# A change to a kernel

A Trainium2 kernel in Tile. Each change is traced through the code before it is run; then its result is given, and at the end why.

## The inputs

The reference program's inputs, by name, type and shape:

~~~text
x: float32 [8, 256, 256]
ctx_1024: float32 [8, 120, 256]
L0_attn_Wq: float32 [256, 1024]
L0_attn_Wk: float32 [256, 1024]
L0_attn_Wv: float32 [256, 1024]
L0_attn_Wo: float32 [1024, 256]
L0_attn_bo: float32 [256]
L0_xattn_Wq: float32 [256, 256]
L0_xattn_Wk: float32 [256, 256]
L0_xattn_Wv: float32 [256, 256]
L0_xattn_gru_wih: float32 [768, 256]
L0_xattn_gru_whh: float32 [768, 256]
L0_xattn_gru_bih: float32 [768]
L0_xattn_gru_bhh: float32 [768]
L0_xattn_slot_norm_w: float32 [256]
L0_xattn_input_norm_w: float32 [256]
L0_ffn_gate_w: float32 [256, 8]
L0_ffn_gate_b: float32 [8]
L0_ffn_sh_w1: float32 [256, 1024]
L0_ffn_sh_b1: float32 [1024]
L0_ffn_sh_w2: float32 [1024, 256]
L0_ffn_sh_b2: float32 [256]
L0_ffn_ew1: float32 [8, 256, 1024]
L0_ffn_eb1: float32 [8, 1024]
L0_ffn_ew2: float32 [8, 1024, 256]
L0_ffn_eb2: float32 [8, 256]
~~~

## The kernel

This version passes the check below.

~~~python
from contextlib import ExitStack
import concourse.bass as bass
import concourse.tile as tile
from concourse import mybir
from concourse.bass import ds, ts
from concourse.masks import make_identity
from concourse._compat import with_exitstack
F32 = mybir.dt.float32
AF = mybir.ActivationFunctionType
ALU = mybir.AluOpType
AX = mybir.AxisListType
B, S, D = 8, 256, 256
NT = B * S
MC = 120
H, HD = 16, 64
NE, FF = 8, 1024
P = 128
DC = D // P
BLK = 512
NBLK = NT // BLK
NSUB = BLK // P
BPB = BLK // S
NPAIR = H // 2
FC = FF // P
ITERS = 3
LN_EPS = 1e-5
RMS_EPS = 1e-6
ATT_EPS = 1e-6
TOPK_EPS = 1e-9
NEG = -1e9
@with_exitstack
def decoder_kernel(
    ctx: ExitStack,
    tc: tile.TileContext,
    x: bass.AP,
    cx: bass.AP,
    wq: bass.AP,
    wk: bass.AP,
    wv: bass.AP,
    wo: bass.AP,
    xwq: bass.AP,
    xwk: bass.AP,
    xwv: bass.AP,
    wihT: bass.AP,
    whhT: bass.AP,
    gate_w: bass.AP,
    sh_w1: bass.AP,
    sh_w2: bass.AP,
    ew1: bass.AP,
    ew2: bass.AP,
    vecs: bass.AP,
    rows: bass.AP,
    b2: bass.AP,
    out: bass.AP,
):
    nc = tc.nc
    const = ctx.enter_context(tc.tile_pool(name="const", bufs=1))
    act = ctx.enter_context(tc.tile_pool(name="act", bufs=1))
    stat = ctx.enter_context(tc.tile_pool(name="stat", bufs=4))
    wff = ctx.enter_context(tc.tile_pool(name="wff", bufs=2))
    ps_big = ctx.enter_context(tc.tile_pool(name="ps_big", bufs=2, space=bass.MemoryType.PSUM))
    ps_bk = ctx.enter_context(tc.tile_pool(name="ps_bk", bufs=4, space=bass.MemoryType.PSUM))
    def big(name):
        return ps_big.tile([P, 2, 512], F32, tag="big", name=name)
    def bank(name):
        return ps_bk.tile([P, 512], F32, tag="bk", name=name)
    flip = [0]
    def evac(dst, src):
        flip[0] ^= 1
        if flip[0]:
            nc.vector.tensor_copy(dst, src)
        else:
            nc.scalar.copy(dst, src)
    X = [act.tile([P, NSUB, D], F32, tag=f"X{i}", name=f"X{i}") for i in range(NBLK)]
    XT = [act.tile([P, DC, BLK], F32, tag=f"XT{i}", name=f"XT{i}") for i in range(NBLK)]
    def load_x(i):
        nc.sync.dma_start(X[i], x[ts(i, BLK), :].rearrange("(n p) d -> p n d", p=P))
    ident = const.tile([P, P], F32, name="ident")
    make_identity(nc, ident)
    ones = const.tile([P, P], F32, name="ones")
    nc.vector.memset(ones, 1.0)
    eps_ln = const.tile([P, 1], F32, name="eps_ln")
    nc.vector.memset(eps_ln, LN_EPS)
    eps_rms = const.tile([P, 1], F32, name="eps_rms")
    nc.vector.memset(eps_rms, RMS_EPS)
    mask = const.tile([P, 384], F32, name="mask")
    nc.vector.memset(mask, 0.0)
    for c0 in (0, 256):
        nc.gpsimd.affine_select(
            out=mask[:, c0 : c0 + P],
            in_=mask[:, c0 : c0 + P],
            compare_op=ALU.is_ge,
            fill=NEG,
            base=0,
            pattern=[[-1, P]],
            channel_multiplier=1,
        )
    rank = const.tile([P, NE], F32, name="rank")
    nc.gpsimd.iota(
        rank, pattern=[[-1, NE]], base=NE, channel_multiplier=0, allow_small_or_imprecise_dtypes=True
    )
    load_x(0)
    vec_sb = const.tile([P, vecs.shape[1]], F32, name="vec_sb")
    row_sb = const.tile([1, rows.shape[1]], F32, name="row_sb")
    b2_sb = const.tile([NE + 1, D], F32, name="b2_sb")
    gate_sb = const.tile([P, DC, NE], F32, name="gate_sb")
    b1c = vec_sb[:, 0 : (NE + 1) * FC].rearrange("p (e c) -> p e c", c=FC)
    v0 = (NE + 1) * FC
    bih = vec_sb[:, v0 : v0 + 6]
    bhh = vec_sb[:, v0 + 6 : v0 + 12]
    w_slot = vec_sb[:, v0 + 12 : v0 + 14]
    w_inp = vec_sb[:, v0 + 14 : v0 + 16]
    bo_row = row_sb[:, 0:D]
    gb_row = row_sb[:, D : D + NE]
    xwq_sb = const.tile([P, DC, D], F32, name="xwq_sb")
    xwk_sb = const.tile([P, DC, D], F32, name="xwk_sb")
    xwv_sb = const.tile([P, DC, D], F32, name="xwv_sb")
    wih_sb = const.tile([P, DC, 3 * D], F32, name="wih_sb")
    whh_sb = const.tile([P, DC, 3 * D], F32, name="whh_sb")
    def load_stage2():
        for t, w in ((xwk_sb, xwk), (xwq_sb, xwq), (xwv_sb, xwv), (wih_sb, wihT), (whh_sb, whhT), (gate_sb, gate_w)):
            nc.sync.dma_start(t, w.rearrange("(c p) o -> p c o", p=P))
        nc.sync.dma_start(b2_sb, b2)
    def load_expert(e):
        w1, w2 = (sh_w1, sh_w2) if e == NE else (ew1[e], ew2[e])
        w1_sb = wff.tile([P, DC, FF], F32, tag="w1", name=f"w1_{e}")
        w2_sb = wff.tile([P, FC, D], F32, tag="w2", name=f"w2_{e}")
        nc.sync.dma_start(w1_sb, w1.rearrange("(c p) f -> p c f", p=P))
        nc.sync.dma_start(w2_sb, w2.rearrange("(c p) d -> p c d", p=P))
        return w1_sb, w2_sb
    def to_feature_major(i):
        for dc in range(DC):
            pt = bank(f"xt_{i}_{dc}")
            for n in range(NSUB):
                nc.tensor.transpose(pt[:, ts(n, P)], X[i][:, n, ts(dc, P)], ident)
            evac(XT[i][:, dc, :], pt)
    def layernorm(i):
        mv = stat.tile([P, NSUB, 2], F32, tag="mv", name="mv")
        for n in range(NSUB):
            st = stat.tile([P, 6], F32, tag="bnst", name="bnst")
            nc.vector.bn_stats(st, X[i][:, n, :])
            nc.vector.bn_aggr(mv[:, n, :], st)
        rstd = stat.tile([P, NSUB], F32, tag="rstd", name="rstd")
        nc.scalar.activation(rstd, mv[:, :, 1], AF.Sqrt, bias=eps_ln)
        nc.vector.reciprocal(rstd, rstd)
        for n in range(NSUB):
            nc.vector.tensor_scalar(
                X[i][:, n, :], X[i][:, n, :], mv[:, n, 0:1], rstd[:, n : n + 1], ALU.subtract, ALU.mult
            )
    with (
        tc.tile_pool(name="a1", bufs=1) as a1,
        tc.tile_pool(name="a2", bufs=2) as a2,
        tc.tile_pool(name="a4", bufs=4) as a4,
    ):
        wq_sb = a1.tile([P, DC, H * HD], F32, name="wq_sb")
        wk_sb = a1.tile([P, DC, H * HD], F32, name="wk_sb")
        wv_sb = a1.tile([P, DC, H * HD], F32, name="wv_sb")
        wo_sb = a1.tile([P, NPAIR, D], F32, name="wo_sb")
        for t, w in ((wv_sb, wv), (wq_sb, wq), (wk_sb, wk), (wo_sb, wo)):
            nc.sync.dma_start(t, w.rearrange("(c p) o -> p c o", p=P))
        nc.sync.dma_start(row_sb, rows)
        for i in range(1, NBLK):
            load_x(i)
        nc.sync.dma_start(vec_sb, vecs)
        load_stage2()
        for i in range(NBLK):
            to_feature_major(i)
            V = []
            for bi in range(BPB):
                v = a2.tile([P, 2, H * HD], F32, tag="v", name=f"v_{i}_{bi}", bufs=3)
                for j in range(2):
                    pv = big(f"pv_{i}_{bi}_{j}")
                    for hf in range(2):
                        for dc in range(DC):
                            nc.tensor.matmul(
                                pv[:, hf, :],
                                XT[i][:, dc, ts(2 * bi + j, P)],
                                wv_sb[:, dc, ts(hf, 512)],
                                start=dc == 0,
                                stop=dc == DC - 1,
                            )
                    evac(v[:, j, :], pv.rearrange("p a b -> p (a b)"))
                V.append(v)
            OT = [a2.tile([P, NPAIR, S], F32, tag="ot", name=f"ot_{i}_{bi}") for bi in range(BPB)]
            for qd in range(H // 4):
                qT = a2.tile([P, 2, BLK], F32, tag="qT", name=f"qT_{i}_{qd}")
                kT = a2.tile([P, 2, BLK], F32, tag="kT", name=f"kT_{i}_{qd}")
                for t, w in ((qT, wq_sb), (kT, wk_sb)):
                    pq = big(f"pq_{i}_{qd}")
                    for pr in range(2):
                        for dc in range(DC):
                            nc.tensor.matmul(
                                pq[:, pr, :],
                                w[:, dc, ts(2 * qd + pr, P)],
                                XT[i][:, dc, :],
                                start=dc == 0,
                                stop=dc == DC - 1,
                            )
                    if t is qT:
                        nc.scalar.mul(t, pq, HD**-0.5)
                    else:
                        nc.vector.tensor_copy(t, pq)
                for bi in range(BPB):
                    t0 = bi * S
                    sc = a2.tile([P, 4, 384], F32, tag="sc", name=f"sc_{i}_{qd}_{bi}", bufs=3)
                    for pr in range(2):
                        pp = big(f"pp_{i}_{qd}_{bi}_{pr}")
                        for hh in range(2):
                            r = slice(hh * HD, (hh + 1) * HD)
                            nc.tensor.matmul(
                                pp[:, hh, 0:P],
                                qT[r, pr, ds(t0, P)],
                                kT[r, pr, ds(t0, P)],
                                start=True,
                                stop=True,
                            )
                            nc.tensor.matmul(
                                pp[:, hh, P:384],
                                qT[r, pr, ds(t0 + P, P)],
                                kT[r, pr, ds(t0, S)],
                                start=True,
                                stop=True,
                            )
                        nc.vector.tensor_tensor(
                            sc[:, ts(pr, 2), :],
                            pp[:, :, 0:384],
                            mask.unsqueeze(1).to_broadcast([P, 2, 384]),
                            ALU.add,
                        )
                    seg = (slice(0, P), slice(P, 384))
                    nmax = stat.tile([P, 2, 4], F32, tag="nmax", name="nmax")
                    sums = stat.tile([P, 2, 4], F32, tag="sums", name="sums")
                    for t in range(2):
                        nc.vector.tensor_reduce(nmax[:, t, :], sc[:, :, seg[t]], AX.X, ALU.max, negate=True)
                    for h in range(4):
                        for t in range(2):
                            nc.scalar.activation(
                                sc[:, h, seg[t]],
                                sc[:, h, seg[t]],
                                AF.Exp,
                                bias=nmax[:, t, h : h + 1],
                                accum_out=sums[:, t, h : h + 1],
                            )
                    nc.vector.reciprocal(sums, sums)
                    for t in range(2):
                        w = seg[t].stop - seg[t].start
                        nc.gpsimd.tensor_tensor(
                            sc[:, :, seg[t]],
                            sc[:, :, seg[t]],
                            sums[:, t, :].unsqueeze(2).to_broadcast([P, 4, w]),
                            ALU.mult,
                        )
                    po = bank(f"po_{i}_{qd}_{bi}").rearrange("p (a b) -> p a b", b=S)
                    for h in range(4):
                        pt = bank(f"pt_{i}_{qd}_{bi}_{h}")
                        for c in range(3):
                            nc.tensor.transpose(pt[:, ts(c, P)], sc[:, h, ts(c, P)], ident)
                        pT = a4.tile([P, 384], F32, tag="pT", name="pT")
                        evac(pT, pt[:, 0:384])
                        r = slice((h % 2) * HD, (h % 2 + 1) * HD)
                        hc = ts(4 * qd + h, HD)
                        nc.tensor.matmul(
                            po[r, h // 2, 0:S], V[bi][:, 0, hc], pT[:, 0:S], start=True, stop=False
                        )
                        nc.tensor.matmul(
                            po[r, h // 2, P:S], V[bi][:, 1, hc], pT[:, S:384], start=False, stop=True
                        )
                    evac(OT[bi][:, ts(qd, 2), :], po)
            for n2 in range(NSUB // 2):
                py = bank(f"py_{i}_{n2}").rearrange("p (a b) -> p a b", b=D)
                for a in range(2):
                    for pr in range(NPAIR):
                        nc.tensor.matmul(
                            py[:, a, :], OT[n2][:, pr, ts(a, P)], wo_sb[:, pr, :], start=pr == 0, stop=False
                        )
                    nc.tensor.matmul(py[:, a, :], ones[0:1, :], bo_row, start=False, stop=True)
                nc.vector.tensor_tensor(X[i][:, ts(n2, 2), :], py, X[i][:, ts(n2, 2), :], ALU.add)
            layernorm(i)
            to_feature_major(i)
    experts = {NE: load_expert(NE), 0: load_expert(0)}
    with tc.tile_pool(name="b1", bufs=1) as b1, tc.tile_pool(name="b2", bufs=2) as b2p:
        M = b1.tile([P, DC, B, MC], F32, name="M")
        G = b1.tile([MC, B, 3 * D], F32, name="G")
        brz = b1.tile([P, 4], F32, name="brz")
        nc.vector.tensor_tensor(brz, bih[:, 0:4], bhh[:, 0:4], ALU.add)
        with tc.tile_pool(name="bp", bufs=1) as bp:
            c_sb = bp.tile([MC, B, D], F32, name="c_sb")
            nc.sync.dma_start(c_sb, cx.rearrange("b m d -> m b d"))
            csq = bp.tile([MC, B, D], F32, name="csq")
            nc.gpsimd.tensor_tensor(csq, c_sb, c_sb, ALU.mult)
            cr = bp.tile([MC, B], F32, name="cr")
            nc.vector.tensor_reduce(cr, csq, AX.X, ALU.add)
            nc.scalar.activation(cr, cr, AF.Sqrt, bias=eps_rms[:MC], scale=1.0 / D)
            nc.vector.reciprocal(cr, cr)
            nc.gpsimd.tensor_tensor(c_sb, c_sb, cr.unsqueeze(2).to_broadcast([MC, B, D]), ALU.mult)
            pnT = bp.tile([P, DC, B, MC], F32, name="pnT")
            for dc in range(DC):
                for hf in range(2):
                    pt = bank(f"pn_{dc}_{hf}")
                    for k in range(4):
                        nc.tensor.transpose(
                            pt[:, ds(k * MC, MC)], c_sb[:, 4 * hf + k, ts(dc, P)], ident[:MC, :MC]
                        )
                    nc.vector.tensor_scalar(
                        pnT[:, dc, ts(hf, 4), :].rearrange("p b m -> p (b m)"),
                        pt[:, 0 : 4 * MC],
                        w_inp[:, dc : dc + 1],
                        None,
                        ALU.mult,
                    )
            AT = bp.tile([P, DC, D], F32, name="AT")
            C = bp.tile([P, DC, 3 * D], F32, name="C")
            for d in range(DC):
                pa = bank(f"pa_{d}")
                for o in range(DC):
                    nc.tensor.matmul(
                        pa[:, 0:D], xwk_sb[:, o, ts(d, P)], xwq_sb[:, o, :], start=o == 0, stop=o == DC - 1
                    )
                evac(AT[:, d, :], pa[:, 0:D])
                pc = big(f"pc_{d}")
                for hf in range(2):
                    for o in range(DC):
                        nc.tensor.matmul(
                            pc[:, hf, 0:384],
                            xwv_sb[:, o, ts(d, P)],
                            wih_sb[:, o, ts(hf, 384)],
                            start=o == 0,
                            stop=o == DC - 1,
                        )
                evac(C[:, d, :].rearrange("p (a b) -> p a b", a=2), pc[:, :, 0:384])
            for d in range(DC):
                for hf in range(2):
                    pm = bank(f"pm_{d}_{hf}")
                    for o in range(DC):
                        nc.tensor.matmul(
                            pm[:, 0 : 4 * MC],
                            AT[:, o, ts(d, P)],
                            pnT[:, o, ts(hf, 4), :].rearrange("p b m -> p (b m)"),
                            start=o == 0,
                            stop=o == DC - 1,
                        )
                    nc.vector.tensor_scalar(
                        M[:, d, ts(hf, 4), :].rearrange("p b m -> p (b m)"),
                        pm[:, 0 : 4 * MC],
                        w_slot[:, d : d + 1],
                        D**-0.5,
                        ALU.mult,
                        ALU.mult,
                    )
            for b in range(B):
                pg = big(f"pg_{b}")
                for hf in range(2):
                    for o in range(DC):
                        nc.tensor.matmul(
                            pg[:MC, hf, 0:384],
                            pnT[:, o, b, :],
                            C[:, o, ts(hf, 384)],
                            start=o == 0,
                            stop=o == DC - 1,
                        )
                evac(G[:, b, :].rearrange("p (a c) -> p a c", a=2), pg[:MC, :, 0:384])
        def attend(it, i):
            sq = b2p.tile([P, DC, BLK], F32, tag="sq", name=f"sq_{it}_{i}")
            nc.gpsimd.tensor_tensor(sq, XT[i], XT[i], ALU.mult)
            pr = bank(f"pr_{it}_{i}")
            for dc in range(DC):
                nc.tensor.matmul(pr[:MC, :], ones[:, :MC], sq[:, dc, :], start=dc == 0, stop=dc == DC - 1)
            rr = b2p.tile([MC, BLK], F32, tag="rr", name=f"rr_{it}_{i}")
            nc.scalar.activation(rr, pr[:MC, :], AF.Sqrt, bias=eps_rms[:MC], scale=1.0 / D)
            nc.vector.reciprocal(rr, rr)
            pz = bank(f"pz_{it}_{i}")
            for bi in range(BPB):
                for dc in range(DC):
                    nc.tensor.matmul(
                        pz[:MC, ts(bi, S)],
                        M[:, dc, BPB * i + bi, :],
                        XT[i][:, dc, ts(bi, S)],
                        start=dc == 0,
                        stop=dc == DC - 1,
                    )
            at = b2p.tile([MC, BPB, S], F32, tag="at", name=f"at_{it}_{i}", bufs=4)
            atf = at.rearrange("p a b -> p (a b)")
            nc.vector.tensor_tensor(atf, pz[:MC, :], rr, ALU.mult)
            nm = stat.tile([MC, BPB], F32, tag="nm", name="nm")
            sm = stat.tile([MC, BPB], F32, tag="sm", name="sm")
            nc.vector.tensor_reduce(nm, at, AX.X, ALU.max, negate=True)
            for bi in range(BPB):
                nc.scalar.activation(
                    at[:, bi, :], at[:, bi, :], AF.Exp, bias=nm[:, bi : bi + 1], accum_out=sm[:, bi : bi + 1]
                )
            nc.vector.reciprocal(sm, sm)
            nc.gpsimd.tensor_tensor(at, at, sm.unsqueeze(2).to_broadcast([MC, BPB, S]), ALU.mult)
            pd = bank(f"pd_{it}_{i}")
            nc.tensor.matmul(pd[:MC, :], ones[:MC, :MC], atf, start=True, stop=True)
            den = b2p.tile([MC, BLK], F32, tag="rr", name=f"den_{it}_{i}")
            nc.vector.tensor_scalar(den, pd[:MC, :], ATT_EPS, None, ALU.add)
            nc.vector.reciprocal(den, den)
            nc.vector.tensor_tensor(atf, atf, den, ALU.mult)
            return at
        def gru(it, i, at):
            sT = XT[i]
            def gate(g, hidden, given):
                pg = big(f"gate_{it}_{i}_{g}")
                for oc in range(DC):
                    o = ts(DC * g + oc, P)
                    if hidden:
                        for dc in range(DC):
                            nc.tensor.matmul(
                                pg[:, oc, :],
                                whh_sb[:, dc, o],
                                sT[:, dc, :],
                                start=dc == 0,
                                stop=not given and dc == DC - 1,
                            )
                    if given:
                        for bi in range(BPB):
                            nc.tensor.matmul(
                                pg[:, oc, ts(bi, S)],
                                G[:, BPB * i + bi, o],
                                at[:, bi, :],
                                start=not hidden,
                                stop=not hidden or bi == BPB - 1,
                            )
                return pg
            def tmp(tag):
                return b2p.tile([P, DC, BLK], F32, tag=tag, name=f"{tag}_{it}_{i}")
            r, z, n = tmp("r"), tmp("z"), tmp("n")
            p_r = gate(0, True, True)
            for oc in range(DC):
                nc.scalar.activation(r[:, oc, :], p_r[:, oc, :], AF.Sigmoid, bias=brz[:, oc : oc + 1])
            p_h = gate(2, True, False)
            for oc in range(DC):
                nc.vector.scalar_tensor_tensor(
                    n[:, oc, :], p_h[:, oc, :], bhh[:, 4 + oc : 5 + oc], r[:, oc, :], ALU.add, ALU.mult
                )
            p_x = gate(2, False, True)
            nc.vector.tensor_tensor(n, p_x, n, ALU.add)
            p_z = gate(1, True, True)
            for oc in range(DC):
                nc.scalar.activation(z[:, oc, :], p_z[:, oc, :], AF.Sigmoid, bias=brz[:, 2 + oc : 3 + oc])
            for oc in range(DC):
                nc.scalar.activation(n[:, oc, :], n[:, oc, :], AF.Tanh, bias=bih[:, 4 + oc : 5 + oc])
            nc.gpsimd.tensor_tensor(r, sT, n, ALU.subtract)
            nc.gpsimd.tensor_tensor(r, r, z, ALU.mult)
            nc.vector.tensor_tensor(sT, r, n, ALU.add)
        for it in range(ITERS):
            ats = [attend(it, i) for i in range(NBLK)]
            for i in range(NBLK):
                gru(it, i, ats[i])
        for i in range(NBLK):
            for n2 in range(NSUB // 2):
                pt = bank(f"st_{i}_{n2}").rearrange("p (a b) -> p a b", b=D)
                for a in range(2):
                    for dc in range(DC):
                        nc.tensor.transpose(
                            pt[:, a, ts(dc, P)], XT[i][:, dc, ts(2 * n2 + a, P)], ident
                        )
                nc.vector.tensor_tensor(X[i][:, ts(n2, 2), :], pt, X[i][:, ts(n2, 2), :], ALU.add)
            layernorm(i)
            to_feature_major(i)
    with tc.tile_pool(name="f1", bufs=1) as f1, tc.tile_pool(name="f2", bufs=2) as f2:
        W = []
        WT = []
        def route(i):
            shape = [P, NSUB, NE]
            def t(name):
                return f2.tile(shape, F32, tag=name, name=f"{name}_{i}")
            def s(name):
                return f2.tile([P, NSUB], F32, tag=name, name=f"{name}_{i}")
            def wide(a):
                return a.unsqueeze(2).to_broadcast(shape)
            def tt(o, a, b, op):
                nc.vector.tensor_tensor(o, a, b, op)
            pl = bank(f"pl_{i}")[:, 0 : NSUB * NE].rearrange("p (n e) -> p n e", e=NE)
            for n in range(NSUB):
                for dc in range(DC):
                    nc.tensor.matmul(
                        pl[:, n, :], XT[i][:, dc, ts(n, P)], gate_sb[:, dc, :], start=dc == 0, stop=False
                    )
                nc.tensor.matmul(pl[:, n, :], ones[0:1, :], gb_row, start=False, stop=True)
            pb, mx, sm = t("pb"), s("mx"), s("sm")
            nc.vector.tensor_reduce(mx, pl, AX.X, ALU.max)
            tt(pb, pl, wide(mx), ALU.subtract)
            nc.scalar.activation(pb, pb, AF.Exp)
            nc.vector.tensor_reduce(sm, pb, AX.X, ALU.add)
            nc.vector.reciprocal(sm, sm)
            tt(pb, pb, wide(sm), ALU.mult)
            rankb = rank.unsqueeze(1).to_broadcast(shape)
            def best(src, k):
                top, first, hot = s(f"top{k}"), s(f"first{k}"), t(f"hot{k}")
                nc.vector.tensor_reduce(top, src, AX.X, ALU.max)
                tt(hot, src, wide(top), ALU.is_equal)
                tt(hot, hot, rankb, ALU.mult)
                nc.vector.tensor_reduce(first, hot, AX.X, ALU.max)
                tt(hot, hot, wide(first), ALU.is_equal)
                return top, hot
            top1, hot1 = best(pb, 1)
            rest = t("rest")
            nc.vector.scalar_tensor_tensor(rest, hot1, -2.0, pb, ALU.mult, ALU.add)
            top2, hot2 = best(rest, 2)
            den = s("den")
            tt(den, top1, top2, ALU.add)
            nc.vector.tensor_scalar(den, den, TOPK_EPS, None, ALU.add)
            nc.vector.reciprocal(den, den)
            tt(hot1, hot1, hot2, ALU.add)
            tt(hot1, hot1, pb, ALU.mult)
            w = f1.tile([P, NSUB, NE + 1], F32, tag=f"w{i}", name=f"w{i}")
            nc.vector.memset(w, 1.0)
            tt(w[:, :, 0:NE], hot1, wide(den), ALU.mult)
            pw = bank(f"pw_{i}")
            for n in range(NSUB):
                nc.tensor.matmul(pw[: NE + 1, ts(n, P)], w[:, n, :], ident, start=True, stop=True)
            wT = f1.tile([NE + 1, BLK], F32, tag=f"wT{i}", name=f"wT{i}")
            nc.vector.tensor_copy(wT, pw[: NE + 1, :])
            W.append(w)
            WT.append(wT)
        def up(e, i):
            w1_sb = experts[e][0]
            hT = f2.tile([P, FC, BLK], F32, tag="hT", name=f"hT_{e}_{i}")
            for c2 in range(FC // 2):
                ph = big(f"ph_{e}_{i}_{c2}")
                for a in range(2):
                    c = 2 * c2 + a
                    for dc in range(DC):
                        nc.tensor.matmul(
                            ph[:, a, :],
                            w1_sb[:, dc, ts(c, P)],
                            XT[i][:, dc, :],
                            start=dc == 0,
                            stop=dc == DC - 1,
                        )
                    nc.scalar.activation(
                        hT[:, c, :], ph[:, a, :], AF.Gelu_apprx_tanh, bias=b1c[:, e, c : c + 1]
                    )
            return hT
        def down(e, i, hT):
            w2_sb = experts[e][1]
            for n2 in range(NSUB // 2):
                po = bank(f"pf_{e}_{i}_{n2}").rearrange("p (a b) -> p a b", b=D)
                for a in range(2):
                    n = 2 * n2 + a
                    for c in range(FC):
                        nc.tensor.matmul(
                            po[:, a, :],
                            hT[:, c, ts(n, P)],
                            w2_sb[:, c, :],
                            start=c == 0,
                            stop=e != NE and c == FC - 1,
                        )
                    if e == NE:
                        nc.tensor.matmul(po[:, a, :], WT[i][:, ts(n, P)], b2_sb, start=False, stop=True)
                if e == NE:
                    xs = X[i][:, ts(n2, 2), :].rearrange("p a b -> p (a b)")
                    nc.vector.scalar_tensor_tensor(
                        xs, xs, 2.0, po.rearrange("p a b -> p (a b)"), ALU.mult, ALU.add
                    )
                else:
                    for a in range(2):
                        n = 2 * n2 + a
                        nc.vector.scalar_tensor_tensor(
                            X[i][:, n, :], po[:, a, :], W[i][:, n, e : e + 1], X[i][:, n, :], ALU.mult, ALU.add
                        )
            if e == NE - 1:
                layernorm(i)
                nc.sync.dma_start(out[ts(i, BLK), :].rearrange("(n p) d -> p n d", p=P), X[i])
        for i in range(NBLK):
            route(i)
        pending = None
        for e in (NE, *range(NE)):
            if e not in experts:
                experts[e] = load_expert(e)
            for i in range(NBLK):
                hT = up(e, i)
                if pending is not None:
                    down(*pending)
                pending = (e, i, hT)
        down(*pending)
def kernel(**inputs):
    import numpy as _np
    import concourse.bacc as _bacc
    import concourse.tile as _tile
    from concourse import mybir as _mybir
    from concourse.bass_utils import run_bass_kernel_spmd as _run
    a = {k: _np.asarray(v) for k, v in inputs.items()}
    def columns(v):
        return v.reshape(-1, P).T
    b1 = _np.concatenate([a["L0_ffn_eb1"].reshape(-1), a["L0_ffn_sh_b1"]])
    vecs = _np.concatenate(
        [
            columns(v)
            for v in (
                b1,
                a["L0_xattn_gru_bih"],
                a["L0_xattn_gru_bhh"],
                a["L0_xattn_slot_norm_w"],
                a["L0_xattn_input_norm_w"],
            )
        ],
        axis=1,
    )
    rows = _np.concatenate([a["L0_attn_bo"], a["L0_ffn_gate_b"]])[None, :]
    b2 = _np.concatenate([a["L0_ffn_eb2"], a["L0_ffn_sh_b2"][None, :]], axis=0)
    args_np = [
        ("x", a["x"].reshape(NT, D)),
        ("ctx", a["ctx_1024"]),
        ("wq", a["L0_attn_Wq"]),
        ("wk", a["L0_attn_Wk"]),
        ("wv", a["L0_attn_Wv"]),
        ("wo", a["L0_attn_Wo"]),
        ("xwq", a["L0_xattn_Wq"]),
        ("xwk", a["L0_xattn_Wk"]),
        ("xwv", a["L0_xattn_Wv"]),
        ("wihT", a["L0_xattn_gru_wih"].T),
        ("whhT", a["L0_xattn_gru_whh"].T),
        ("gate_w", a["L0_ffn_gate_w"]),
        ("sh_w1", a["L0_ffn_sh_w1"]),
        ("sh_w2", a["L0_ffn_sh_w2"]),
        ("ew1", a["L0_ffn_ew1"]),
        ("ew2", a["L0_ffn_ew2"]),
        ("vecs", vecs),
        ("rows", rows),
        ("b2", b2),
    ]
    nc = _bacc.Bacc("TRN2", target_bir_lowering=False, num_devices=1)
    arrays, args = {}, []
    for name, v in args_np:
        v = _np.ascontiguousarray(v)
        arrays[f"in_{name}_dram"] = v
        args.append(
            nc.dram_tensor(f"in_{name}_dram", v.shape, _mybir.dt.from_np(v.dtype), kind="ExternalInput").ap()
        )
    args.append(nc.dram_tensor("out_0_dram", (NT, D), F32, kind="ExternalOutput").ap())
    with _tile.TileContext(nc) as tc:
        decoder_kernel(tc, *args)
    r = _run(nc, [arrays], core_ids=[0])
    return r.results[0]["out_0_dram"].reshape(B, S, D)
~~~

## The check

Each version is built for the chip and then run in the instruction-level simulator with its race detector on. The run must end, and the outputs must be finite and agree with the reference within bounds. A version can fail by a data race, a semaphore race, a deadlock, NaN or inf, wrong values, a read of memory that it has not written, or a refusal by the build. The simulator fills memory that was never written with NaN and refuses most reads of bytes that still belong to an earlier tile. Tile gives a tile its slot at its first write; tiles of one tag take their slots in the order in which the code first writes them, while other ready work may be reordered; a deadlock over slots is found when the kernel is built.

## Change 1, to the kernel above

~~~diff
--- before.py
+++ after.py
@@ -6,6 +6,7 @@
 from concourse.masks import make_identity
 from concourse._compat import with_exitstack
 F32 = mybir.dt.float32
+I32 = mybir.dt.int32
 AF = mybir.ActivationFunctionType
 ALU = mybir.AluOpType
 AX = mybir.AxisListType
@@ -23,6 +24,9 @@
 NPAIR = H // 2
 FC = FF // P
 ITERS = 3
+RT = 256
+NTILE = (2 * NT + NE * (RT - 1)) // RT
+NSTEP = NT // RT
 LN_EPS = 1e-5
 RMS_EPS = 1e-6
 ATT_EPS = 1e-6
@@ -57,7 +61,6 @@
     const = ctx.enter_context(tc.tile_pool(name="const", bufs=1))
     act = ctx.enter_context(tc.tile_pool(name="act", bufs=1))
     stat = ctx.enter_context(tc.tile_pool(name="stat", bufs=4))
-    wff = ctx.enter_context(tc.tile_pool(name="wff", bufs=2))
     ps_big = ctx.enter_context(tc.tile_pool(name="ps_big", bufs=2, space=bass.MemoryType.PSUM))
     ps_bk = ctx.enter_context(tc.tile_pool(name="ps_bk", bufs=4, space=bass.MemoryType.PSUM))
     def big(name):
@@ -121,12 +124,11 @@
         for t, w in ((xwk_sb, xwk), (xwq_sb, xwq), (xwv_sb, xwv), (wih_sb, wihT), (whh_sb, whhT), (gate_sb, gate_w)):
             nc.sync.dma_start(t, w.rearrange("(c p) o -> p c o", p=P))
         nc.sync.dma_start(b2_sb, b2)
-    def load_expert(e):
-        w1, w2 = (sh_w1, sh_w2) if e == NE else (ew1[e], ew2[e])
-        w1_sb = wff.tile([P, DC, FF], F32, tag="w1", name=f"w1_{e}")
-        w2_sb = wff.tile([P, FC, D], F32, tag="w2", name=f"w2_{e}")
-        nc.sync.dma_start(w1_sb, w1.rearrange("(c p) f -> p c f", p=P))
-        nc.sync.dma_start(w2_sb, w2.rearrange("(c p) d -> p c d", p=P))
+    def load_shared():
+        w1_sb = const.tile([P, DC, FF], F32, name="sh1")
+        w2_sb = const.tile([P, FC, D], F32, name="sh2")
+        nc.sync.dma_start(w1_sb, sh_w1.rearrange("(c p) f -> p c f", p=P))
+        nc.sync.dma_start(w2_sb, sh_w2.rearrange("(c p) d -> p c d", p=P))
         return w1_sb, w2_sb
     def to_feature_major(i):
         for dc in range(DC):
@@ -134,18 +136,18 @@
             for n in range(NSUB):
                 nc.tensor.transpose(pt[:, ts(n, P)], X[i][:, n, ts(dc, P)], ident)
             evac(XT[i][:, dc, :], pt)
-    def layernorm(i):
+    def layernorm(x):
         mv = stat.tile([P, NSUB, 2], F32, tag="mv", name="mv")
         for n in range(NSUB):
             st = stat.tile([P, 6], F32, tag="bnst", name="bnst")
-            nc.vector.bn_stats(st, X[i][:, n, :])
+            nc.vector.bn_stats(st, x[:, n, :])
             nc.vector.bn_aggr(mv[:, n, :], st)
         rstd = stat.tile([P, NSUB], F32, tag="rstd", name="rstd")
         nc.scalar.activation(rstd, mv[:, :, 1], AF.Sqrt, bias=eps_ln)
         nc.vector.reciprocal(rstd, rstd)
         for n in range(NSUB):
             nc.vector.tensor_scalar(
-                X[i][:, n, :], X[i][:, n, :], mv[:, n, 0:1], rstd[:, n : n + 1], ALU.subtract, ALU.mult
+                x[:, n, :], x[:, n, :], mv[:, n, 0:1], rstd[:, n : n + 1], ALU.subtract, ALU.mult
             )
     with (
         tc.tile_pool(name="a1", bufs=1) as a1,
@@ -275,9 +277,9 @@
                         )
                     nc.tensor.matmul(py[:, a, :], ones[0:1, :], bo_row, start=False, stop=True)
                 nc.vector.tensor_tensor(X[i][:, ts(n2, 2), :], py, X[i][:, ts(n2, 2), :], ALU.add)
-            layernorm(i)
+            layernorm(X[i])
             to_feature_major(i)
-    experts = {NE: load_expert(NE), 0: load_expert(0)}
+    shared = load_shared()
     with tc.tile_pool(name="b1", bufs=1) as b1, tc.tile_pool(name="b2", bufs=2) as b2p:
         M = b1.tile([P, DC, B, MC], F32, name="M")
         G = b1.tile([MC, B, 3 * D], F32, name="G")
@@ -456,11 +458,42 @@
                             pt[:, a, ts(dc, P)], XT[i][:, dc, ts(2 * n2 + a, P)], ident
                         )
                 nc.vector.tensor_tensor(X[i][:, ts(n2, 2), :], pt, X[i][:, ts(n2, 2), :], ALU.add)
-            layernorm(i)
+            layernorm(X[i])
             to_feature_major(i)
-    with tc.tile_pool(name="f1", bufs=1) as f1, tc.tile_pool(name="f2", bufs=2) as f2:
-        W = []
+    with (
+        tc.tile_pool(name="f1", bufs=1) as f1,
+        tc.tile_pool(name="f2", bufs=2) as f2,
+        tc.tile_pool(name="wff", bufs=2) as wff,
+    ):
+        xd = tc.dram_tile([NTILE * RT, D], F32, name="xd")
+        yd = tc.dram_tile([NTILE * RT, D], F32, name="yd")
+        nsub_all = NBLK * NSUB
+        hot1 = f1.tile([P, nsub_all, NE], F32, name="hot1")
+        hot2 = f1.tile([P, nsub_all, NE], F32, name="hot2")
+        wt1 = f1.tile([P, nsub_all], F32, name="wt1")
+        wt2 = f1.tile([P, nsub_all], F32, name="wt2")
         WT = []
+        upper = f1.tile([P, P], F32, name="upper")
+        nc.vector.memset(upper, 1.0)
+        nc.gpsimd.affine_select(
+            out=upper,
+            in_=upper,
+            compare_op=ALU.is_gt,
+            fill=0.0,
+            base=0,
+            pattern=[[1, P]],
+            channel_multiplier=-1,
+        )
+        steps = f1.tile([P, NSTEP], F32, name="steps")
+        nc.gpsimd.iota(
+            steps, pattern=[[RT, NSTEP]], base=0, channel_multiplier=0, allow_small_or_imprecise_dtypes=True
+        )
+        tiles = f1.tile([P, NTILE], F32, name="tiles")
+        nc.gpsimd.iota(
+            tiles, pattern=[[1, NTILE]], base=0, channel_multiplier=0, allow_small_or_imprecise_dtypes=True
+        )
+        def tt(o, a, b, op):
+            nc.vector.tensor_tensor(o, a, b, op)
         def route(i):
             shape = [P, NSUB, NE]
             def t(name):
@@ -469,8 +502,6 @@
                 return f2.tile([P, NSUB], F32, tag=name, name=f"{name}_{i}")
             def wide(a):
                 return a.unsqueeze(2).to_broadcast(shape)
-            def tt(o, a, b, op):
-                nc.vector.tensor_tensor(o, a, b, op)
             pl = bank(f"pl_{i}")[:, 0 : NSUB * NE].rearrange("p (n e) -> p n e", e=NE)
             for n in range(NSUB):
                 for dc in range(DC):
@@ -486,95 +517,212 @@
             nc.vector.reciprocal(sm, sm)
             tt(pb, pb, wide(sm), ALU.mult)
             rankb = rank.unsqueeze(1).to_broadcast(shape)
-            def best(src, k):
-                top, first, hot = s(f"top{k}"), s(f"first{k}"), t(f"hot{k}")
+            def best(src, k, hot):
+                top, first = s(f"top{k}"), s(f"first{k}")
                 nc.vector.tensor_reduce(top, src, AX.X, ALU.max)
                 tt(hot, src, wide(top), ALU.is_equal)
                 tt(hot, hot, rankb, ALU.mult)
                 nc.vector.tensor_reduce(first, hot, AX.X, ALU.max)
                 tt(hot, hot, wide(first), ALU.is_equal)
-                return top, hot
-            top1, hot1 = best(pb, 1)
+                return top
+            blk = ts(i, NSUB)
+            top1 = best(pb, 1, hot1[:, blk, :])
             rest = t("rest")
-            nc.vector.scalar_tensor_tensor(rest, hot1, -2.0, pb, ALU.mult, ALU.add)
-            top2, hot2 = best(rest, 2)
+            nc.vector.scalar_tensor_tensor(rest, hot1[:, blk, :], -2.0, pb, ALU.mult, ALU.add)
+            top2 = best(rest, 2, hot2[:, blk, :])
             den = s("den")
             tt(den, top1, top2, ALU.add)
             nc.vector.tensor_scalar(den, den, TOPK_EPS, None, ALU.add)
             nc.vector.reciprocal(den, den)
-            tt(hot1, hot1, hot2, ALU.add)
-            tt(hot1, hot1, pb, ALU.mult)
-            w = f1.tile([P, NSUB, NE + 1], F32, tag=f"w{i}", name=f"w{i}")
+            tt(wt1[:, blk], top1, den, ALU.mult)
+            tt(wt2[:, blk], top2, den, ALU.mult)
+            w = f2.tile([P, NSUB, NE + 1], F32, tag="w", name=f"w{i}")
+            both = t("both")
             nc.vector.memset(w, 1.0)
-            tt(w[:, :, 0:NE], hot1, wide(den), ALU.mult)
+            tt(both, hot1[:, blk, :], hot2[:, blk, :], ALU.add)
+            tt(both, both, pb, ALU.mult)
+            tt(w[:, :, 0:NE], both, wide(den), ALU.mult)
             pw = bank(f"pw_{i}")
             for n in range(NSUB):
                 nc.tensor.matmul(pw[: NE + 1, ts(n, P)], w[:, n, :], ident, start=True, stop=True)
             wT = f1.tile([NE + 1, BLK], F32, tag=f"wT{i}", name=f"wT{i}")
             nc.vector.tensor_copy(wT, pw[: NE + 1, :])
-            W.append(w)
             WT.append(wT)
-        def up(e, i):
-            w1_sb = experts[e][0]
-            hT = f2.tile([P, FC, BLK], F32, tag="hT", name=f"hT_{e}_{i}")
+        def place():
+            shape = [P, nsub_all, NE]
+            cur = f1.tile(shape, F32, name="cur")
+            tt(cur, hot1, hot2, ALU.add)
+            pc = bank("place").rearrange("p (a n e) -> p a n e", n=nsub_all, e=NE)
+            for a, tri in ((0, upper), (1, ones)):
+                nc.tensor.matmul(
+                    pc[:, a, :, :].rearrange("p n e -> p (n e)"),
+                    tri,
+                    cur.rearrange("p n e -> p (n e)"),
+                    start=True,
+                    stop=True,
+                )
+            run = [f1.tile(shape, F32, name=f"run{k}") for k in range(2)]
+            nc.vector.tensor_copy(run[0], pc[:, 1, :, :])
+            k, step = 0, 1
+            while step < nsub_all:
+                nc.vector.tensor_copy(run[1 - k][:, 0:step, :], run[k][:, 0:step, :])
+                tt(run[1 - k][:, step:, :], run[k][:, step:, :], run[k][:, : nsub_all - step, :], ALU.add)
+                k, step = 1 - k, 2 * step
+            total = run[k][:, nsub_all - 1, :]
+            more = f1.tile([P, NE, NSTEP], F32, name="more")
+            tt(
+                more,
+                total.unsqueeze(2).to_broadcast([P, NE, NSTEP]),
+                steps.unsqueeze(1).to_broadcast([P, NE, NSTEP]),
+                ALU.is_gt,
+            )
+            num = f1.tile([P, NE], F32, name="num")
+            nc.vector.tensor_reduce(num, more, AX.X, ALU.add)
+            end = [f1.tile([P, NE], F32, name=f"end{k}") for k in range(2)]
+            nc.vector.tensor_copy(end[0], num)
+            q, step = 0, 1
+            while step < NE:
+                nc.vector.tensor_copy(end[1 - q][:, 0:step], end[q][:, 0:step])
+                tt(end[1 - q][:, step:], end[q][:, step:], end[q][:, : NE - step], ALU.add)
+                q, step = 1 - q, 2 * step
+            base = f1.tile([P, NE], F32, name="base")
+            tt(base, end[q], num, ALU.subtract)
+            nc.vector.tensor_scalar(base, base, float(RT), None, ALU.mult)
+            past = f1.tile([P, NTILE, NE], F32, name="past")
+            tt(
+                past,
+                end[q].unsqueeze(1).to_broadcast([P, NTILE, NE]),
+                tiles.unsqueeze(2).to_broadcast([P, NTILE, NE]),
+                ALU.is_le,
+            )
+            te = f1.tile([P, NTILE], F32, name="te")
+            nc.vector.tensor_reduce(te, past, AX.X, ALU.add)
+            nc.vector.tensor_scalar(te, te, float(NE - 1), None, ALU.min)
+            tei = f1.tile([P, NTILE], I32, name="tei")
+            nc.vector.tensor_copy(tei, te)
+            tt(run[k], run[k], pc[:, 1, :, :], ALU.subtract)
+            tt(run[k], run[k], pc[:, 0, :, :], ALU.add)
+            tt(run[k], run[k], base.unsqueeze(1).to_broadcast(shape), ALU.add)
+            slots = []
+            for j, hot in enumerate((hot1, hot2)):
+                tt(hot, hot, run[k], ALU.mult)
+                row = f1.tile([P, nsub_all], F32, name=f"row{j}")
+                nc.vector.tensor_reduce(row, hot, AX.X, ALU.add)
+                slot = f1.tile([P, nsub_all], I32, name=f"slot{j}")
+                nc.vector.tensor_copy(slot, row)
+                slots.append(slot)
+            return slots, tei
+        def up(w1_sb, bias, rhs, name, width):
+            hT = f2.tile([P, FC, width], F32, tag=f"hT{width}", name=f"hT_{name}")
             for c2 in range(FC // 2):
-                ph = big(f"ph_{e}_{i}_{c2}")
+                ph = big(f"ph_{name}_{c2}")
                 for a in range(2):
                     c = 2 * c2 + a
                     for dc in range(DC):
                         nc.tensor.matmul(
-                            ph[:, a, :],
+                            ph[:, a, 0:width],
                             w1_sb[:, dc, ts(c, P)],
-                            XT[i][:, dc, :],
+                            rhs[:, dc, :],
                             start=dc == 0,
                             stop=dc == DC - 1,
                         )
                     nc.scalar.activation(
-                        hT[:, c, :], ph[:, a, :], AF.Gelu_apprx_tanh, bias=b1c[:, e, c : c + 1]
+                        hT[:, c, :], ph[:, a, 0:width], AF.Gelu_apprx_tanh, bias=bias[:, c : c + 1]
                     )
             return hT
-        def down(e, i, hT):
-            w2_sb = experts[e][1]
+        Z = [f1.tile([P, NSUB, D], F32, name=f"Z{i}") for i in range(NBLK)]
+        def shared_up(i):
+            return up(shared[0], b1c[:, NE, :], XT[i], f"s{i}", BLK)
+        def shared_down(i, hT):
+            w2_sb = shared[1]
             for n2 in range(NSUB // 2):
-                po = bank(f"pf_{e}_{i}_{n2}").rearrange("p (a b) -> p a b", b=D)
+                po = bank(f"pf_s{i}_{n2}").rearrange("p (a b) -> p a b", b=D)
                 for a in range(2):
                     n = 2 * n2 + a
                     for c in range(FC):
-                        nc.tensor.matmul(
-                            po[:, a, :],
-                            hT[:, c, ts(n, P)],
-                            w2_sb[:, c, :],
-                            start=c == 0,
-                            stop=e != NE and c == FC - 1,
-                        )
-                    if e == NE:
-                        nc.tensor.matmul(po[:, a, :], WT[i][:, ts(n, P)], b2_sb, start=False, stop=True)
-                if e == NE:
-                    xs = X[i][:, ts(n2, 2), :].rearrange("p a b -> p (a b)")
-                    nc.vector.scalar_tensor_tensor(
-                        xs, xs, 2.0, po.rearrange("p a b -> p (a b)"), ALU.mult, ALU.add
-                    )
-                else:
-                    for a in range(2):
-                        n = 2 * n2 + a
-                        nc.vector.scalar_tensor_tensor(
-                            X[i][:, n, :], po[:, a, :], W[i][:, n, e : e + 1], X[i][:, n, :], ALU.mult, ALU.add
-                        )
-            if e == NE - 1:
-                layernorm(i)
-                nc.sync.dma_start(out[ts(i, BLK), :].rearrange("(n p) d -> p n d", p=P), X[i])
+                        nc.tensor.matmul(po[:, a, :], hT[:, c, ts(n, P)], w2_sb[:, c, :], start=c == 0, stop=False)
+                    nc.tensor.matmul(po[:, a, :], WT[i][:, ts(n, P)], b2_sb, start=False, stop=True)
+                nc.vector.scalar_tensor_tensor(
+                    Z[i][:, ts(n2, 2), :].rearrange("p a b -> p (a b)"),
+                    X[i][:, ts(n2, 2), :].rearrange("p a b -> p (a b)"),
+                    2.0,
+                    po.rearrange("p a b -> p (a b)"),
+                    ALU.mult,
+                    ALU.add,
+                )
+        def tile_in(t):
+            xg = f2.tile([P, 2, D], F32, tag="xg", name=f"xg_{t}")
+            nc.sync.dma_start(xg, xd[ts(t, RT), :].rearrange("(n p) d -> p n d", p=P))
+            e = nc.sync.value_load(tei[0:1, t : t + 1], min_val=0, max_val=NE - 1)
+            w1_sb = wff.tile([P, DC, FF], F32, tag="w1", name=f"w1_{t}")
+            w2_sb = wff.tile([P, FC, D], F32, tag="w2", name=f"w2_{t}")
+            bt = f2.tile([P, FC], F32, tag="bt", name=f"bt_{t}")
+            nc.sync.dma_start(bt, vecs[:, ds(e * FC, FC)])
+            nc.sync.dma_start(w1_sb, ew1[ds(e, 1), :, :].rearrange("e (c p) f -> p (e c) f", p=P))
+            nc.sync.dma_start(w2_sb, ew2[ds(e, 1), :, :].rearrange("e (c p) d -> p (e c) d", p=P))
+            pt = bank(f"xg_{t}").rearrange("p (c r) -> p c r", c=DC)
+            for dc in range(DC):
+                for n in range(2):
+                    nc.tensor.transpose(pt[:, dc, ts(n, P)], xg[:, n, ts(dc, P)], ident)
+            xgT = f2.tile([P, DC, RT], F32, tag="xgT", name=f"xgT_{t}")
+            nc.vector.tensor_copy(xgT, pt)
+            return w1_sb, w2_sb, bt, xgT
+        def tile_down(t, w2_sb, hT):
+            po = bank(f"pf_{t}").rearrange("p (a b) -> p a b", b=D)
+            for a in range(2):
+                for c in range(FC):
+                    nc.tensor.matmul(
+                        po[:, a, :], hT[:, c, ts(a, P)], w2_sb[:, c, :], start=c == 0, stop=c == FC - 1
+                    )
+            yo = f2.tile([P, 2, D], F32, tag="yo", name=f"yo_{t}")
+            nc.vector.tensor_copy(yo, po)
+            nc.sync.dma_start(yd[ts(t, RT), :].rearrange("(n p) d -> p n d", p=P), yo)
         for i in range(NBLK):
             route(i)
+        slots, tei = place()
+        for i in range(NBLK):
+            for n in range(NSUB):
+                for slot in slots:
+                    g = i * NSUB + n
+                    nc.gpsimd.indirect_dma_start(
+                        out=xd[:, :],
+                        out_offset=bass.IndirectOffsetOnAxis(ap=slot[:, g : g + 1], axis=0),
+                        in_=X[i][:, n, :],
+                        in_offset=None,
+                    )
         pending = None
-        for e in (NE, *range(NE)):
-            if e not in experts:
-                experts[e] = load_expert(e)
-            for i in range(NBLK):
-                hT = up(e, i)
-                if pending is not None:
-                    down(*pending)
-                pending = (e, i, hT)
-        down(*pending)
+        for i in range(NBLK // 2):
+            hT = shared_up(i)
+            if pending is not None:
+                shared_down(*pending)
+            pending = (i, hT)
+        shared_down(*pending)
+        pending = None
+        for t in range(NTILE):
+            w1_sb, w2_sb, bt, xgT = tile_in(t)
+            hT = up(w1_sb, bt, xgT, f"t{t}", RT)
+            if pending is not None:
+                tile_down(*pending)
+            pending = (t, w2_sb, hT)
+        tile_down(*pending)
+        for i in range(NBLK // 2, NBLK):
+            shared_down(i, shared_up(i))
+        for i in range(NBLK):
+            for n in range(NSUB):
+                g = i * NSUB + n
+                for slot, wt in zip(slots, (wt1, wt2)):
+                    y = f2.tile([P, D], F32, tag="y", name=f"y_{g}", bufs=6)
+                    nc.gpsimd.indirect_dma_start(
+                        out=y,
+                        out_offset=None,
+                        in_=yd[:, :],
+                        in_offset=bass.IndirectOffsetOnAxis(ap=slot[:, g : g + 1], axis=0),
+                    )
+                    nc.vector.scalar_tensor_tensor(
+                        Z[i][:, n, :], y, wt[:, g : g + 1], Z[i][:, n, :], ALU.mult, ALU.add
+                    )
+            layernorm(Z[i])
+            nc.sync.dma_start(out[ts(i, BLK), :].rearrange("(n p) d -> p n d", p=P), Z[i])
 def kernel(**inputs):
     import numpy as _np
     import concourse.bacc as _bacc
~~~

### Trace

1. The diff, in its order.
   - Constants: `I32`, `RT` = 256, `NTILE` = (4096 + 8·255)//256 = 6136//256 = 23, `NSTEP` = 8.
   - `wff` moves into the last block. `load_shared` puts `sh1` and `sh2`, 8192 B each, into `const`.
   - `layernorm` takes a tile.
   - New DRAM tiles `xd` and `yd`, [5888, 256]. New f1 tiles: `hot1`, `hot2`, `wt1`, `wt2`, `upper`, `steps`, `tiles`.
   - `route` writes slices of `hot1`, `hot2`, `wt1` and `wt2`. `place()` uses one `bk` bank and computes row slots and `tei`.
   - `up` takes a width, giving tags `hT512` and `hT256`. `Z[i]` replaces X as accumulator.
   - `tile_in` and `tile_down` work on 256 gathered rows. 32 scatters go into `xd`, 32 gathers come from `yd`.

2. Does the last block fit? const: 23584 + 16384 = 39968 B. act: 32768 B. stat: about 900 B. f1: Z 16384, wT 8192, the rest about 5 KB, so about 29.5 KB. f2: `hT512` 32768, `hT256` 16384, `xg`, `xgT` and `yo` 12288, `y` 6144, small tags about 1.6 KB, so about 69.2 KB. wff: 32768 B. The sum is about 205 KB against about 208 KiB. More than 5 KiB remains. The earlier phases shrink, since 32768 B of `wff` became 16384 B of `const`.

3. Is NTILE large enough? The sum of ceil(c_e/256) is at most (4096 + 8·255)/256 = 23.97, so at most 23. The largest slot is below 5888. No index leaves `xd`.

4. Does `place()` rank correctly? `upper` keeps 1 where j − p > 0, so the matmul gives for output m the count over p < m, an exclusive prefix. `ones` gives the column totals. Both products have `start=True` in one bank, at columns 0–127 and 128–255. By the Trainium skill's PSUM page, first_mm clears bits and not data, and each group is a single matmul, so neither sum is harmed. Each `tt` on `pc` has only one PSUM input.
   The scan has steps 1, 2, 4, 8, so k goes 0, 1, 0, 1, 0. `run[0]` holds the inclusive sum. Minus its own total, plus the prefix, plus `base` gives the row. For NE = 8 there are three steps and q ends at 1. `steps` 0..1792 with is_gt gives ceil(total/256), up to 8 for 2048. `past` counts the experts with end ≤ t, so tile t gets the right expert, clamped to 7. All values are small integers, exact in fp32. A token's two experts differ, so its two slots differ and no index repeats.

5. Are the weights right? `best(pb, 1, ...)` leaves a one-hot in the `hot1` slice. `rest` subtracts 2 there, and `top2` is the second probability. `wt1` and `wt2` are top/den after the reciprocal of `den`. `both` rebuilds the old `w` for the bias product. `hot1` and `hot2` are multiplied by `run[k]` only after `cur` was formed. The arithmetic closes.

6. Can slots deadlock? Iteration t writes `w1_t` and `w2_t`, which need the slots of t−2. `tile_down(t-2)` was emitted in iteration t−1, before them. For t = 0 and 1 the slots are free. At t = 22, tile 20 was finished in iteration 21. `hT256` follows the same rule. `hT512`: `shared_up(1)` precedes `shared_down(0)`, two live with two buffers. For i = 2, 3 each up is followed by its down. `y` has six buffers, each consumed at once. No cycle.

7. Are the dynamic reads legal? `e` lies in 0..7. `ds(e * FC, FC)` ends at column 63 of `vecs`, whose first 64 columns are the expert biases. `ew1[ds(e, 1)]` merged as `(e c)` has e of size 1. The destination shapes match: [128, 2, 1024] and [128, 8, 256]. `value_load` reads `tei`, written by `tensor_copy`. Up to 23 loaded registers could be live if loads move early; the Trainium skill does not say how many fit. That stays a small doubt.

8. Are the DRAM round trips ordered? The scatters write `xd[:, :]` and the tile loads read `xd[ts(t, RT), :]`. They are tile accesses of declared overlap, so Tile orders the loads after the scatters. The gathers from `yd[:, :]` follow all 23 stores. X is not written while the scatters read it, since `Z` takes the sums.

9. Who writes every row of `xd` before `nc.sync.dma_start(xg, xd[ts(t, RT), :]...)`? The only writers are the scatters: 16 sub-blocks × 2 slots × 128 rows = 4096 distinct rows. The tile loop reads 23·256 = 5888 rows. So 1792 rows are read without a write, on any routing. With expert counts near 512, say 530, an expert owns three tiles and the third holds 18 real rows and 238 unwritten ones. Tiles past the last `end` are unwritten entirely. No memset or zero store touches `xd`.

10. What do those rows hold? Never-written memory is NaN under this check. If the load passes it on, `xg` receives NaN in the partitions of the padding rows. Then `nc.tensor.transpose(pt[:, dc, ts(n, P)], xg[:, n, ts(dc, P)], ident)` runs. The Trainium skill describes the PE transpose as a matmul with transpose_mode on, `out = in.T @ identity`. If evaluated as a product, 0·NaN spreads into the columns of real rows of the same 128-row half, and the gathered outputs become NaN. If it only moves values, NaN stays in the padding columns of `xgT`.

11. Is it confined in the second case? In `up`, each column of `ph` depends only on its own column of `rhs`, so the NaN columns go through Gelu into `hT`. In `tile_down` the output row r uses only `hT[:, c, r]`, so padding rows of `yo` and `yd` are NaN. The gathers take only assigned slots. The final output could then be finite, but NaN has still passed through matmul, activation and copy in every run, and a check of values on the way meets it.

12. Ranking. The certain fact is the read of 1792 unwritten DRAM rows, which supplies NaN to PE, ScalarE and VectorE. The stated behaviour is a NaN fill, while refusal is stated for bytes of an earlier tile, so the forecast symptom is NaN, first at the transposes or their results. A report naming it as an unwritten read is the near alternative. A pass remains possible only if that DRAM comes up finite or NaN in dead rows is tolerated. Space, slots and index arithmetic all closed.

Verdict before the run: it produces NaN or inf (chance of passing: 24 in 100).

### Result

The version produced NaN or inf.

~~~text
NonfiniteError: xd_3976 has 58368 nan elements, 89.0625%
~~~

## Trying a fix

Step 9 found it, and step 10 the NaN fill. In `xd_3976`, 58368 NaN elements at 89.0625% make 65536 elements, one `RT` by `D` tile; 228 of its 256 rows were never scattered. Every row of `xd` needs a finite value before the scatters.

~~~diff
--- before.py
+++ after.py
@@ -468,4 +468,8 @@
         xd = tc.dram_tile([NTILE * RT, D], F32, name="xd")
         yd = tc.dram_tile([NTILE * RT, D], F32, name="yd")
+        zero = f1.tile([P, 2, D], F32, name="zero")
+        nc.vector.memset(zero, 0.0)
+        for t in range(NTILE):
+            nc.sync.dma_start(xd[ts(t, RT), :].rearrange("(n p) d -> p n d", p=P), zero)
         nsub_all = NBLK * NSUB
         hot1 = f1.tile([P, nsub_all, NE], F32, name="hot1")
~~~

The 23 stores cover all 5888 rows, and the scatters, which name `xd[:, :]`, should be ordered after them. Padding rows then stay finite through both products, and every row of `yd` is written finite. The new tile takes 2048 B per partition, less than the space that step 2 leaves. The remaining risks are a fault in the gathers or dynamic loads that the NaN hid, and wrong tracking of the overlapping writes. Chance of passing: 81 in 100.

The patched version passed the check.

The patched version passed, though it was not run on a chip. The patch cures the fault: its 23 stores define all 5888 rows before the scatters overwrite 4096 of them. Strictly, only the 1792 rows that no scatter writes need a value, and they need it before the loads; the routing picks those rows at run time, so the patch fills every row first. The run also met no fault in the gathers or dynamic loads. It does not show which order Tile chose elsewhere. The scatters now wait for these stores. Zeroing `xd` ahead of the attention block would be another place.

## Why change 1 failed

The deciding rule is stated with the check: memory that was never written is NaN. Before the change no such rows existed, because every expert read `XT[i]`, which `to_feature_major` and `gru` write in full, and nothing passed through a padded DRAM buffer.

On a chip those rows would hold leftover bytes. The gathers never select their outputs, and each column stays separate in `up` and `tile_down`. Harm hangs on whether an fp32 PE transpose spreads a leftover NaN to real rows; the Trainium skill's TensorE page gives `out = in.T @ identity`, and the case was not run.

The trace in hindsight. The forecast of NaN was right, and step 9 decided it. Step 12 is false where it puts NaN "first at the transposes or their results", while the message names `xd`, the DRAM source of the load ahead of them. For the same reason step 11's claim that NaN passes through matmul, activation and copy "in every run", and step 12's that the read supplies NaN to the three engines, are false for this run, which was stopped at `xd`. The result settles step 12's doubts whether that DRAM would come up finite or NaN in dead rows be tolerated: neither held. Step 7's doubt about up to 23 live `value_load` registers is closed for this check only, by the patched version, which keeps those loads. Step 10's question whether the transpose spreads NaN stays open. Step 8 rested on Tile's overlap tracking of the DRAM tiles, and so does the patch.

To carry over. When a change scatters rows into a buffer padded to whole tiles and then reads whole tiles, count the rows written against the rows read, and find who writes the padding before the first load.
